# A change to a kernel

A Trainium2 kernel in raw Bass. Each change is traced through the code before it is run; then its result is given, and at the end why.

## The inputs

From the reference program:

~~~python
kernel_name = 'mk_conv_seq_d2_conv_nchw384_r4_2826e3'
~~~

The reference program's inputs, by name, type and shape:

~~~text
x: float32 [16, 96, 56, 56]
L0_conv_dw_w: float32 [96, 1, 7, 7]
L0_conv_dw_b: float32 [96]
L0_conv_ln_w: float32 [96]
L0_conv_ln_b: float32 [96]
L0_conv_w1: float32 [96, 384]
L0_conv_b1: float32 [384]
L0_conv_grn_gamma: float32 [384]
L0_conv_grn_beta: float32 [384]
L0_conv_w2: float32 [384, 96]
L0_conv_b2: float32 [96]
L1_conv_weight: float32 [96, 1, 3, 3]
L1_conv_bias: float32 [96]
~~~

## The kernel

This version passes the check below.

~~~python
from contextlib import ExitStack
import numpy as np
import concourse.bass as bass
from concourse import mybir
ALU = mybir.AluOpType
ACT = mybir.ActivationFunctionType
AX = mybir.AxisListType
F32 = mybir.dt.float32
F32R = mybir.dt.float32r
BF16 = mybir.dt.bfloat16
I32 = mybir.dt.int32
U32 = mybir.dt.uint32
NIMG, C, H, W = 16, 96, 56, 56
HID = 4 * C
HW = H * W
PAIR = 2 * W
NPAIR = H // 2
JP = NPAIR + 1
CB = 4
RUN = 4 * W
NRUN = H // 4
CR = CB * NRUN
CM = 2 * CR
NI2 = NIMG // 2
IG = 4
G = NIMG // IG
NBATCH = C // CB
NBODY = NBATCH // 2
HALO = 2
SLOTS = NPAIR + 2 * HALO
NPIX = NIMG * NPAIR
NCOL = NIMG * JP
LSTEP = 64
TW = 2 * LSTEP
LPAD = LSTEP
CH = 448
NCH = HW // CH
MT = HID // 128
FIX = 65536.0
AHEAD = ((0, 1), (2,), (3,), ())
AHEAD0 = ((), (0, 1), (2,), (3,))
LN_EPS = 1e-6
GRN_EPS = 1e-6
SQ_SPLIT = 4
SQ_WIDE = SQ_SPLIT * CH
Z_USES = ((NCH + 1) // 2, NCH // 2)
LEAD = 2
FIRST_LEAD = 3
def need(eng, sem, value):
    if isinstance(value, int) and value <= 0:
        return
    eng.wait_ge(sem, value)
def forwards(v, n):
    (part, (bank, _), (step, _)) = v.ap
    return bass.AP(tensor=v.tensor, offset=v.offset + W - 1,
                   ap=[part, [W, n], [bank, 2], [-1, W]])
def z_slot(p, t):
    return 2 * p + t % 2
def build(nc, x, dw_w, dw_b, ln_w, ln_b, w1, b1, grn_gamma, grn_beta, w2, b2, cw, cb, out):
    y_dram = nc.dram_tensor("y_scratch", (NIMG, C, H, W), F32)
    z_dram = nc.dram_tensor("z_scratch", (NIMG, C, H, W), F32)
    st_dram = nc.dram_tensor("stats_scratch", (NIMG, HW), F32)
    KA, KC = 4, 2
    lines_a = nc.dram_tensor("lines_a", (LPAD + C * TW * KA + TW + LPAD,), F32)
    lines_c = nc.dram_tensor("lines_c", (LPAD + C * TW * KC + TW + LPAD,), BF16)
    with ExitStack() as ctx:
        def sb(name, shape, dt=F32):
            return ctx.enter_context(nc.sbuf_tensor(name, shape, dt))
        def sem(name):
            return ctx.enter_context(nc.semaphore(name))
        ident = sb("ident", [128, 128])
        ones = sb("ones", [128, 128])
        halves = sb("halves", [128, MT])
        bias_a = sb("bias_a", [TW, C])
        bias_c = sb("bias_c", [TW, C])
        rk = sb("rk", [TW, C])
        ck = sb("ck", [TW, C])
        w1h = sb("w1h", [C, HID], F32R)
        w1l = sb("w1l", [C, HID], F32R)
        b1t = sb("b1t", [128, MT])
        b1g = sb("b1g", [128, MT])
        w2r = sb("w2r", [128, MT, C])
        w2s = sb("w2s", [128, 2, MT, C])
        gam = sb("gam", [128, MT])
        bet = sb("bet", [128, MT])
        lnw = sb("lnw", [C, 1])
        lnb = sb("lnb", [C, 1])
        b2c = sb("b2c", [C, 1])
        cvec = sb("cvec", [C, 1])
        ss = sb("ss", [128, 2, MT, 2])
        ss3 = sb("ss3", [128, MT])
        gx = sb("gx", [128, MT])
        gsum = sb("gsum", [128, 1])
        gden = sb("gden", [128, 1])
        grec = sb("grec", [128, 1])
        gnx = sb("gnx", [128, MT])
        gsc = sb("gsc", [128, MT])
        ARENA, ARENA_R = 28672, 18816
        arena = sb("arena", [128, ARENA])
        arena_r = sb("arena_r", [128, ARENA_R], F32R)
        class Carve:
            def __init__(self, region, limit):
                self.region, self.limit, self.at = region, limit, 0
            def __call__(self, parts, *dims):
                size = int(np.prod(dims))
                v = self.region[0:parts, self.at:self.at + size]
                self.at += size
                assert self.at <= self.limit, self.at
                if len(dims) > 1:
                    names = "abcdef"[:len(dims)]
                    v = v.rearrange(f"p ({' '.join(names)}) -> p {' '.join(names)}",
                                    **{n: d for n, d in zip(names[1:], dims[1:])})
                return v
        conv, conv_r = Carve(arena, ARENA), Carve(arena_r, ARENA_R)
        xin = conv(CM, 2, NI2, RUN)
        toep = conv(PAIR, 2, CB, KA * TW)
        toep_h = conv_r(PAIR, 2, CB, KA * TW)
        toep_l = conv_r(PAIR, 2, CB, KA * TW)
        xt_h = conv_r(PAIR, 2, CB, SLOTS, NIMG)
        xt_l = conv_r(PAIR, 2, CB, SLOTS, NIMG)
        yt = conv(TW, 2, NI2, 2, 2, CB * NRUN)
        ost = conv(CM, 2, NI2, RUN)
        m2 = conv(TW, NPIX)
        dev = conv(TW, NPIX)
        dsq = conv(TW, 2, NPIX)
        rstd = conv(TW, NPIX)
        var = conv(TW, NPIX)
        root = conv(TW, NPIX)
        rstd_in = conv(TW, NPIX)
        res1 = conv(IG * NPAIR, G * PAIR)
        wa = conv(C, 49)
        wc = conv(C, 9)
        wc1 = conv(C, 9)
        wc2 = conv(C, 9)
        wc3 = conv(C, 9)
        la = conv(C, KA * TW)
        lc = conv(C, KC * TW)
        w1r = conv(C, HID)
        w1g = conv(C, HID)
        lcb = conv(C, KC * TW // 2).bitcast(BF16)
        zrow = conv(1, TW + LPAD)
        bq = [conv(TW, C) for _ in range(3)]
        toep_b = toep[:, 0, 0:2].rearrange("p c n -> p (c n)").bitcast(BF16).rearrange("p (s c n) -> p s c n", s=2, c=CB)
        mlp, mlp_r = Carve(arena, ARENA), Carve(arena_r, ARENA_R)
        yraw = mlp_r(C, 2, HW).bitcast(F32)
        rb = mlp_r(C, 2, HW).bitcast(F32)
        yh = mlp_r(C, HW)
        yl = mlp_r(C, HW)
        hid0 = mlp(128, MT, HW)
        ct = mlp(C, 2, CH)
        xr = mlp(C, HW)
        rt = mlp(C, 2, CH).bitcast(I32)
        zt = mlp(C, 4, CH)
        sqd = mlp(128, SQ_WIDE // 2).bitcast(BF16)
        hid = [hid0, mlp(128, MT, HW)]
        sqv = mlp(128, SQ_WIDE)
        BANK = 512
        psum = ctx.enter_context(nc.psum_tensor("psum", [128, 8, BANK], F32))
        bank = [psum[:, i, :] for i in range(8)]
        p_in, p_conv = bank[0:2], bank[2:4]
        p_back = {"a": [psum[:, 4:6, :]], "c": [psum[:, 4:6, :], psum[:, 6:8, :]]}
        mean = bank[6][:, 0:NPIX]
        p_stat = psum[:, 0:2, :]
        p_h, p_o = bank[0:3], bank[6:8]
        vt = [b[0:C, 0:CH] for b in bank[3:5]]
        dt = bank[5][0:C, 0:CH]
        p_grn = [b[:, CH:CH + MT] for b in p_o]
        small_in = sem("small_in")
        c_in = sem("c_in")
        bias_in = sem("bias_in")
        dw_in = sem("dw_in")
        t_first = [sem(f"t_first{k}") for k in range(CB)]
        consts = sem("consts")
        prep = sem("prep")
        dve_chain = sem("dve_chain")
        halo = sem("halo")
        lines_made = sem("lines_made")
        lines_out = sem("lines_out")
        w1_made = sem("w1_made")
        b1_mm = sem("b1_mm")
        b1_made = sem("b1_made")
        stages = {k: {n: sem(f"{k}_{n}") for n in ("x0", "x1", "t0", "t1", "st0", "st1", "th", "tl", "tin", "xh", "xt",
                                                   "conv", "yt", "ytd", "back", "out")} for k in "ac"}
        wel = sem("wel")
        tables_turn = sem("tables_turn")
        m2_done = sem("m2_done")
        c_early = [sem(f"c_early{b}") for b in range(2)]
        var_ready = sem("var_ready")
        root_ready = sem("root_ready")
        stat_in = sem("stat_in")
        stat_t = sem("stat_t")
        stat_rows = sem("stat_rows")
        stat_out = sem("stat_out")
        y_in = [sem("y_in0"), sem("y_in1")]
        x_in = [sem(f"x_in{t}") for t in range(NCH)]
        r_in = [sem("r_in0"), sem("r_in1")]
        r_first = sem("r_first")
        t_in = [[sem(f"t_in{p}_{t}") for t in range(NCH)] for p in range(2)]
        scale_done = sem("scale_done")
        yh_ready = sem("yh_ready")
        yn_ready = sem("yn_ready")
        xc_ready = sem("xc_ready")
        h_done = sem("h_done")
        gelu_done = sem("gelu_done")
        sq_act = sem("sq_act")
        sq_dve = sem("sq_dve")
        ss_ready = sem("ss_ready")
        gx_ready = sem("gx_ready")
        gsum_done = sem("gsum_done")
        grn_step = sem("grn_step")
        w2_ready = sem("w2_ready")
        o_done = sem("o_done")
        v_ready = sem("v_ready")
        r_ready = sem("r_ready")
        d_ready = sem("d_ready")
        z_ready = sem("z_ready")
        z_out = [sem(f"z_out{i}") for i in range(4)]
        def tile_group(v, p, s, h):
            return v[:, p, :, HALO + h:HALO + NPAIR:2, IG * s:IG * s + IG]
        def bank_group(s, h):
            return p_in[s % 2][0:PAIR, IG * CR * h:IG * CR * (h + 1)].rearrange("p (i c m) -> p c m i", i=IG, c=CB)
        def rows_group(p, s):
            i = IG // 2 * s
            return ost[:, p, i:i + IG // 2, :].rearrange("p i (n r w) -> p (i n) r w", r=2, w=W)
        def evicted(eng, S, b, s):
            if S is stages["a"]:
                need(eng, S["yt"], CB * b + s + 1)
            elif s == CB - 1:
                need(eng, S["ytd"], b + 1)
            else:
                need(eng, S["yt"], (CB - 1) * b + s + 1)
        def bodies(eng, body, peeled=1):
            for it in range(peeled):
                body(it, it == 0, False)
            with eng.Fori(peeled, NBODY - 1) as it:
                body(it, False, False)
            body(NBODY - 1, False, True)
        def steps(eng, step):
            step(0, 0)
            step(1, 1)
            step(2, 0)
            with eng.Fori(1, (NIMG - 2) // 2) as q:
                step(2 * q + 1, 1)
                step(2 * q + 2, 0)
            step(NIMG - 1, 1)
            step(NIMG, 0)
        x_v = x.rearrange("b c h w -> b c (h w)")
        y_v = y_dram.ap().rearrange("b c h w -> b c (h w)")
        z_v = z_dram.ap().rearrange("b c h w -> b c (h w)")
        out_v = out.rearrange("b c h w -> b c (h w)")
        NSMALL = 8
        def by_vector(i, m, part):
            return isinstance(i, int) and (i == 0 and (part == 0 or m == 0) or i == NIMG - 1 and part == 1 and m == 0)
        V_FIRST, V_LAST = MT + 1, 1
        def act_squares(i, m, part):
            if isinstance(i, int) and i == 0:
                return max(m - 1, 0)
            n = 2 * MT * i - V_FIRST + MT * part + m
            return n - V_LAST if isinstance(i, int) and i == NIMG - 1 and part == 1 and m > 0 else n
        block = ctx.enter_context(nc.Block())
        @block.sync
        def _(sp):
            def load_rows(S, src, b, s):
                rows_of = src.rearrange("(i g) c (m t) -> g (c m) i t", g=2, t=RUN)
                for g in range(2):
                    sp.dma_start(xin[CR * g:CR * g + CR, s, :, :], rows_of[g][bass.ds(b * CR, CR)]).then_inc(S[f"x{s}"], 16)
            sp.dma_start(wa, dw_w.rearrange("c o h w -> c (o h w)")).then_inc(dw_in, 16)
            def half_rows(g):
                sp.dma_start(xin[CR * g:CR * g + CR, 0, :, :],
                             x_v.rearrange("(i g) c (m t) -> g (c m) i t", g=2, t=RUN)[g][0:CR]).then_inc(stages["a"]["x0"], 16)
            half_rows(0)
            def store_lines(lines, made, zrow, kt):
                end = LPAD + C * TW * kt
                sp.dma_start(lines.ap()[LPAD:end].rearrange("(c n) -> c n", c=C), made).then_inc(lines_out, 16)
                sp.dma_start(lines.ap()[0:LPAD].rearrange("(o n) -> o n", o=1), zrow[:, 0:LPAD]).then_inc(lines_out, 16)
                sp.dma_start(lines.ap()[end:end + TW + LPAD].rearrange("(o n) -> o n", o=1), zrow).then_inc(lines_out, 16)
            sp.wait_ge(lines_made, 1)
            store_lines(lines_a, la, zrow, KA)
            half_rows(1)
            sp.wait_ge(lines_out, 3 * 16)
            def load_tables(S, lines, kt, buf, b, s):
                for r in range(2):
                    shifted = bass.AP(tensor=lines, offset=b * (CB * kt * TW) + LPAD + r * LSTEP - (W - 1),
                                      ap=[[1, W], [kt * TW, CB], [1, kt * TW]])
                    sp.dma_start(buf[W * r:W * r + W, s, :, 0:kt * TW], shifted).then_inc(S[f"t{s}"], 16)
            def tables_a(b, s):
                need(sp, stages["a"]["tl"], CB * (b - 1))
                load_tables(stages["a"], lines_a, KA, toep, b, s)
            def tables_c(b, s):
                need(sp, stages["c"]["th"], b - 1)
                load_tables(stages["c"], lines_c, KC, toep_b, b, s)
            def conv_transfers(S, src, dst, tables, lag):
                runs_of = dst.rearrange("(i g) c (m t) -> g (c m) i t", g=2, t=RUN)
                def store(b, s):
                    sp.wait_ge(S["out"], G * b + G)
                    for g in range(2):
                        sp.dma_start(runs_of[g][bass.ds(b * CR, CR)], ost[CR * g:CR * g + CR, s, :, :]).then_inc(S[f"st{s}"], 16)
                def body(it, first, last):
                    for s in range(2):
                        b = 2 * it + s
                        if not (last and s == 1) and not (isinstance(b, int) and b == 0):
                            need(sp, S["tin"], G * b)
                            load_rows(S, src, b + 1, 1 - s)
                            tables(b + 1, 1 - s)
                        if not (isinstance(b, int) and b < lag):
                            store(b - lag, (s + lag) % 2)
                bodies(sp, body, 2)
                for b in range(NBATCH - lag, NBATCH):
                    store(b, b % 2)
            for k in range(CB):
                for r in range(2):
                    shifted = bass.AP(tensor=lines_a, offset=k * (KA * TW) + LPAD + r * LSTEP - (W - 1), ap=[[1, W], [1, KA * TW]])
                    sp.dma_start(toep[W * r:W * r + W, 0, k, :], shifted).then_inc(t_first[k], 16)
            load_rows(stages["a"], x_v, 1, 1)
            tables_a(1, 1)
            for dst, src in ((w1r, w1),
                             (w2r[:, :, :], w2.rearrange("(t p) c -> p t c", p=128))):
                sp.dma_start(dst, src).then_inc(small_in, 16)
            conv_transfers(stages["a"], x_v, y_v, tables_a, 2)
            sp.wait_ge(lines_made, 2)
            store_lines(lines_c, lcb, zrow.bitcast(BF16)[:, 0:TW + LPAD], KC)
            for s in range(2):
                sp.wait_ge(stages["a"][f"st{s}"], 32 * NBODY)
            sp.wait_ge(lines_out, 6 * 16)
            def load_y(i, p):
                sp.dma_start(yraw[:, p, :], y_v[i]).then_inc(y_in[p], 16)
            def load_next(i, p, t):
                need(sp, scale_done, NCH * (i - 2) + t + 1)
                cols = slice(CH * t, CH * t + CH)
                sp.dma_start(yraw[:, p, cols], y_v[i][:, cols]).then_inc(t_in[p][t], 16)
                sp.dma_start(rb[:, p, cols], st_dram.ap().rearrange("(i o) t -> i o t", o=1)[i][:, cols].to_broadcast([C, CH])).then_inc(t_in[p][t], 16)
            def load_x(i, t):
                need(sp, v_ready, NCH * (i - 1) + t + 1)
                sp.dma_start(xr[:, CH * t:CH * t + CH], x_v[i][:, CH * t:CH * t + CH]).then_inc(x_in[t], 16)
            def store_z(i, p, t):
                sp.wait_ge(z_ready, NCH * i + t + 1)
                sp.dma_start(z_v[i][:, CH * t:CH * t + CH], zt[:, z_slot(p, t), :]).then_inc(z_out[z_slot(p, t)], 16)
            def step(i, p, more_y=True, more_x=True):
                for t in range(NCH):
                    if more_y:
                        load_next(i + 2, p, t)
                    store_z(i - 1, 1 - p, t)
                    if more_x:
                        load_x(i, t)
            load_y(0, 0)
            sp.wait_ge(r_in[0], 16)
            load_y(1, 1)
            for t in range(NCH):
                load_x(0, t)
            for t in range(NCH):
                load_next(2, 0, t)
            step(1, 1)
            step(2, 0)
            with sp.Fori(1, (NIMG - 4) // 2) as q:
                step(2 * q + 1, 1)
                step(2 * q + 2, 0)
            step(NIMG - 3, 1)
            step(NIMG - 2, 0, more_y=False)
            step(NIMG - 1, 1, more_y=False)
            def first_rows(b, i0, i1, done):
                rows_of = z_v.rearrange("(i g) c (m t) -> g (c m) i t", g=2, t=RUN)
                for g in range(2):
                    sp.dma_start(xin[CR * g:CR * g + CR, b, i0:i1, :], rows_of[g][CR * b:CR * b + CR][:, i0:i1]).then_inc(done, 16)
            sp.wait_ge(o_done, NCH * (NIMG - 1))
            for k in range(4):
                sp.wait_ge(z_out[k], 16 * Z_USES[k % 2] * (NIMG // 2 - 1))
            for b in range(2):
                first_rows(b, 0, NI2 - 1, c_early[b])
                tables_c(b, b)
            step(NIMG, 0, more_y=False, more_x=False)
            for k in range(4):
                sp.wait_ge(z_out[k], 16 * Z_USES[k % 2] * NIMG // 2)
            for b in range(2):
                first_rows(b, NI2 - 1, NI2, stages["c"][f"x{b}"])
            conv_transfers(stages["c"], z_v, out_v, tables_c, 3)
            for s in range(2):
                sp.wait_ge(stages["c"][f"st{s}"], 32 * NBODY)
        @block.gpsimd
        def _(pool):
            pool.memset(ident[:, :], 0.0).then_inc(prep, 1)
            pool.iota(rk[:, :].bitcast(I32), pattern=[[1, C]], base=1, channel_multiplier=0).then_inc(prep, 1)
            pool.memset(ones[:, :], 1.0).then_inc(consts, 1)
            pool.memset(halves[:, :], 0.5).then_inc(prep, 1)
            pool.wait_ge(prep, 3)
            pool.affine_select(out=ident[:, :], in_=ident[:, :], compare_op=ALU.not_equal, fill=1.0,
                               base=0, pattern=[[-1, 128]], channel_multiplier=1).then_inc(consts, 1)
            pool.wait_ge(consts, 2)
            A = stages["a"]
            pool.wait_ge(halo, 1)
            def table_low(b, s, p):
                pool.wait_ge(A["th"], CB * b + s + 1)
                need(pool, A["conv"], CB * (b - 2) + s + 1)
                pool.tensor_tensor(toep_l[:, p, s, :], toep[:, p, s, :], toep_h[:, p, s, :].bitcast(F32), ALU.subtract).then_inc(A["tl"], 1)
            for s in range(CB):
                table_low(0, s, 0)
            def add(it, first, last):
                for k in range(2 * CB):
                    p, s = divmod(k, CB)
                    b = 2 * it + p
                    n = CB * b + s
                    if not (last and p == 1):
                        for q in (AHEAD0 if first and p == 0 else AHEAD)[s]:
                            table_low(b + 1, q, 1 - p)
                    pool.wait_ge(wel, 3 * n + 3)
                    need(pool, m2_done, n)
                    pool.tensor_tensor(m2, m2, dsq[:, k % 2, :], ALU.add).then_inc(m2_done, 1)
            bodies(pool, add)
            pool.wait_ge(stages["a"]["conv"], C)
            def low(i, p, t):
                n = NCH * i + t
                pool.wait_ge(yh_ready, n + 1)
                need(pool, h_done, MT * (n + 1 - NCH))
                pool.tensor_tensor(yl[:, CH * t:CH * t + CH], ct[:, (t + p) % 2, :], yh[:, CH * t:CH * t + CH].bitcast(F32),
                                   ALU.subtract).then_inc(yn_ready, 1)
            def step(i, p):
                fixed = isinstance(i, int)
                for t in range(NCH):
                    if t == (2 if fixed and i == 0 else NCH - 1) and not (fixed and i == NIMG):
                        pool.wait_ge(ss_ready, i + 1)
                        pool.tensor_tensor(gx[:, :], ss3[:, :], halves[:, :], ALU.pow).then_inc(gx_ready, 1)
                    if not (fixed and i >= NIMG - 1):
                        low(i + 1, 1 - p, t)
            for t in range(NCH):
                low(0, 0, t)
            steps(pool, step)
            pool.wait_ge(h_done, MT * NCH * NIMG)
            for v in (xt_h, xt_l):
                for slots in (slice(0, HALO), slice(HALO + NPAIR, SLOTS)):
                    pool.memset(v[:, :, :, slots, :].bitcast(F32), 0.0).then_inc(halo, 1)
            S = stages["c"]
            def tables(it, first, last):
                for p in range(2):
                    b = 2 * it + p
                    pool.wait_ge(S[f"t{p}"], 16 * (b - p) + 32)
                    need(pool, S["conv"], CB * (b - 1))
                    pool.sem_inc(tables_turn, 1)
                    pool.wait_ge(halo, 5)
                    pool.tensor_copy(toep_h[:, p, :, 0:KC * TW], toep_b[:, p]).then_inc(S["th"], 1)
            bodies(pool, tables)
        @block.tensor
        def _(pe):
            pe.wait_ge(consts, 2)
            def bias_products():
                pe.wait_ge(small_in, 16 * NSMALL)
                pe.wait_ge(w1_made, 1)
                for t in range(MT):
                    nc.tensor.matmul(bank[7][:, t:t + 1], w1r[:, 128 * t:128 * t + 128], lnb[:, :], start=True, stop=True)
                nc.tensor.matmul(bank[7][0:C, LSTEP:LSTEP + HID], ones[0:C, 0:C], w1g, start=True, stop=True)
                for t in range(MT):
                    mm = nc.tensor.matmul(bank[7][0:C, 8:9], w2r[:, t, :], bet[:, t:t + 1], start=(t == 0), stop=(t == MT - 1))
                mm.then_inc(b1_mm, 1)
            def conv_stage(S, kt, slot0, parts, between=None):
                def tin(b, s, p):
                    n = G * b + s
                    if S is stages["c"] and isinstance(b, int) and b < 2:
                        if s == 0:
                            pe.wait_ge(c_early[b], 32)
                        if s == G - 1:
                            pe.wait_ge(S[f"x{b}"], 32)
                    elif s == 0:
                        pe.wait_ge(S[f"x{p}"], 16 * (b - p) + 32)
                    need(pe, S["xt"], n - 1)
                    for h in range(2):
                        for i in range(IG // 2):
                            at = CM * (IG // 2 * h + i)
                            mm = nc.tensor.transpose(p_in[s % 2][0:PAIR, at:at + CM],
                                                     xin[:, p, IG // 2 * s + i, PAIR * h:PAIR * h + PAIR], ident[0:CM, 0:CM])
                    mm.then_inc(S["tin"], 1)
                def convolve(b, s, p, then_back):
                    n = CB * b + s
                    if S is stages["a"]:
                        pe.wait_ge(S["th"], n + 1)
                    channel = n
                    if s == 0:
                        if S is stages["c"]:
                            pe.wait_ge(S["th"], b + 1)
                        pe.wait_ge(S["xt"], G * b + G)
                    if s >= 2:
                        evicted(pe, S, b, s - 2)
                    elif not (isinstance(b, int) and b == 0):
                        evicted(pe, S, b - 1, s + 2)
                    todo = [(k, w, v) for k in range(kt) for w, v in parts]
                    for n, (k, w, v) in enumerate(todo):
                        if then_back and n == len(todo) - 1:
                            back_waits(b - 1, s)
                        if w is toep_l and k == 0:
                            pe.wait_ge(S["tl"], channel + 1)
                        mm = nc.tensor.matmul(p_conv[s % 2][:, 0:NCOL], w[:, p, s, TW * k:TW * k + TW],
                                              v[:, p, s, slot0 + k:slot0 + k + JP, :].rearrange("p j i -> p (j i)"),
                                              start=(n == 0), stop=(n == len(todo) - 1))
                    mm.then_inc(S["conv"], 1)
                outs = p_back["a" if S is stages["a"] else "c"]
                def back_waits(b, s):
                    if s == 0:
                        if S is stages["c"]:
                            evicted(pe, S, b, CB - 2)
                        evicted(pe, S, b, CB - 1)
                    need(pe, S["out"], G * b + s + 1 - len(outs))
                    if between and isinstance(b, int) and (b, s) == (0, 1):
                        pe.wait_ge(b1_made, 2)
                def back(b, s, p):
                    for n in range(IG):
                        i, h = divmod(n, 2)
                        i += IG // 2 * s
                        for r in range(2):
                            q = LSTEP * (1 - r)
                            mm = nc.tensor.transpose(outs[s % len(outs)][0:CM, 1 - r, W * n:W * n + W],
                                                     yt[q:q + W, p, i, (h + 1 - r) % 2].rearrange("p g m -> p (g m)"),
                                                     ident[q:q + W, q:q + W])
                    mm.then_inc(S["back"], 1)
                for s in range(G):
                    tin(0, s, 0)
                def body(it, first, last):
                    for p in range(2):
                        b = 2 * it + p
                        if between and first and p == 1:
                            between()
                        for s in range(G):
                            if not (last and p == 1):
                                for q in (AHEAD0 if first and p == 0 else AHEAD)[s]:
                                    tin(b + 1, q, 1 - p)
                            convolve(b, s, p, not (first and p == 0))
                            if not (first and p == 0):
                                back(b - 1, s, 1 - p)
                bodies(pe, body)
                for s in range(G):
                    back_waits(NBATCH - 1, s)
                    back(NBATCH - 1, s, 1)
            conv_stage(stages["a"], KA, 0, ((toep_h, xt_h), (toep_h, xt_l), (toep_l, xt_h)), bias_products)
            pe.wait_ge(stages["a"]["out"], C)
            pe.wait_ge(stat_in, 1)
            for g in range(G):
                for r in range(2):
                    a = LSTEP * (1 - r)
                    mm = nc.tensor.transpose(p_stat[0:IG * NPAIR, 1 - r, W * g:W * g + W],
                                             rstd_in[a:a + W, IG * NPAIR * g:IG * NPAIR * (g + 1)], ident[a:a + W, a:a + W])
            mm.then_inc(stat_t, 1)
            def up(i, p, t):
                pe.wait_ge(yn_ready, NCH * i + t + 1)
                for m in range(MT):
                    need(pe, gelu_done, MT * (NCH * i + t) + m + 1 - MT)
                    w, cols = slice(128 * m, 128 * m + 128), slice(CH * t, CH * t + CH)
                    nc.tensor.matmul(p_h[m][:, 0:CH], w1h[:, w], yh[:, cols], start=True, stop=False)
                    nc.tensor.matmul(p_h[m][:, 0:CH], w1h[:, w], yl[:, cols], start=False, stop=False)
                    nc.tensor.matmul(p_h[m][:, 0:CH], w1l[:, w], yh[:, cols], start=False, stop=True).then_inc(h_done, 1)
            def down(i, p, t):
                if t == 0:
                    pe.wait_ge(w2_ready, i + 1)
                need(pe, v_ready, NCH * i + t - 1)
                k = (t + p) % 2
                for m in range(MT):
                    mm = nc.tensor.matmul(p_o[k][0:C, 0:CH], w2s[:, p, m, :], hid[p][:, m, CH * t:CH * t + CH],
                                          start=(m == 0), stop=(m == MT - 1))
                mm.then_inc(o_done, 1)
            def step(i, p):
                fixed = isinstance(i, int)
                head, tail = fixed and i == 0, fixed and i == NIMG
                lead = FIRST_LEAD if fixed and i == 1 else LEAD
                for t in range(NCH + lead):
                    if t < NCH and not tail:
                        up(i, p, t)
                    if t == (1 if fixed and i == 1 else 0) and not head:
                        pe.wait_ge(gx_ready, i)
                        need(pe, v_ready, NCH * (i - 1) - 1)
                        nc.tensor.matmul(p_grn[1 - p], ones[:, :], gx[:, :], start=True, stop=True).then_inc(gsum_done, 1)
                    if t >= lead and not head:
                        down(i - 1, 1 - p, t - lead)
            steps(pe, step)
            conv_stage(stages["c"], KC, 1, ((toep_h, xt_h), (toep_h, xt_l)))
        @block.scalar
        def _(act):
            for dst, src, done in ((wc, cw.rearrange("c o h w -> c (o h w)"), c_in),
                                   (bq[0], cb.rearrange("(o c) -> o c", o=1).to_broadcast([TW, C]), c_in),
                                   (bias_a[:, :], dw_b.rearrange("(o c) -> o c", o=1).to_broadcast([TW, C]), bias_in),
                                   (b1t[:, :], b1.rearrange("(t p) -> p t", p=128), small_in),
                                   (gam[:, :], grn_gamma.rearrange("(t p) -> p t", p=128), small_in),
                                   (bet[:, :], grn_beta.rearrange("(t p) -> p t", p=128), small_in),
                                   (lnw[:, :], ln_w.rearrange("(p o) -> p o", o=1), small_in),
                                   (lnb[:, :], ln_b.rearrange("(p o) -> p o", o=1), small_in),
                                   (b2c[:, :], b2.rearrange("(p o) -> p o", o=1), small_in)):
                act.dma_start(dst, src, allow_slow_non_contiguous=True).then_inc(done, 16)
            act.wait_ge(prep, 3)
            nc.scalar.activation(gnx[:, :], halves[:, :], ACT.Identity)
            act.wait_ge(halo, 1)
            def conv_stage(S, bias, scale, rows_too):
                def xt_copy(b, s, p):
                    act.wait_ge(S["tin"], G * b + s + 1)
                    if s == 0:
                        need(act, S["conv"], CB * (b - 1))
                    for h in range(2):
                        ins = nc.scalar.activation(tile_group(xt_h, p, s, h), bank_group(s, h), ACT.Identity)
                    ins.then_inc(S["xh"], 1)
                def yt_copy(b, s, p):
                    n = CB * b + s
                    act.wait_ge(S["conv"], n + 1)
                    if isinstance(b, int) and b == 0 and s == 0 and rows_too:
                        act.wait_ge(bias_in, 16)
                    if s == 0:
                        need(act, S["back"], G * (b - 1))
                    if S is stages["a"]:
                        need(act, wel, 3 * (n - 2 * CB) + 1)
                    cols = p_conv[s % 2][:, 0:NCOL].rearrange("p (j i g) -> p i g j", i=NI2, g=2)
                    to = yt[:, p].rearrange("p i q g (c m) -> p q i g c m", c=CB)[:, :, :, :, s, :]
                    for part, q, shift in ((slice(0, TW), 1, 0), (slice(0, LSTEP), 0, 0), (slice(LSTEP, TW), 0, 1)):
                        j = q + 2 * shift
                        ins = nc.scalar.activation(to[part, q], cols[part, :, :, j:j + 2 * NRUN - 1:2], ACT.Identity,
                                                   bias=bias[part, bass.ds(n, 1)], scale=scale)
                    ins.then_inc(S["yt"], 1)
                outs = p_back["a" if S is stages["a"] else "c"]
                def out_copy(b, s, p):
                    act.wait_ge(S["back"], G * b + s + 1)
                    if s == 0:
                        need(act, S[f"st{p}"], 16 * (b - p))
                    nc.scalar.activation(rows_group(p, s), forwards(outs[s % len(outs)][0:CM], IG), ACT.Identity).then_inc(S["out"], 1)
                def table_high(b, s, p):
                    if isinstance(b, int) and b == 0:
                        act.wait_ge(t_first[s], 32)
                    elif s == 0:
                        act.wait_ge(S[f"t{p}"], 16 * (b - p) + 32 * p)
                    need(act, S["conv"], CB * (b - 2) + s + 1)
                    nc.scalar.activation(toep_h[:, p, s, :], toep[:, p, s, :], ACT.Identity).then_inc(S["th"], 1)
                for s in range(G):
                    if rows_too and s == G - 1:
                        table_high(0, 0, 0)
                    xt_copy(0, s, 0)
                if rows_too:
                    for s in range(1, CB):
                        table_high(0, s, 0)
                def body(it, first, last):
                    for p in range(2):
                        b = 2 * it + p
                        for s in range(G):
                            if not (last and p == 1):
                                for q in (AHEAD0 if first and p == 0 else AHEAD)[s]:
                                    xt_copy(b + 1, q, 1 - p)
                                    if rows_too:
                                        table_high(b + 1, q, 1 - p)
                            if rows_too or s < CB - 1:
                                yt_copy(b, s, p)
                            if rows_too and not (first and p == 0):
                                out_copy(b - 1, s, 1 - p)
                bodies(act, body)
                if rows_too:
                    for s in range(G):
                        out_copy(NBATCH - 1, s, 1)
            conv_stage(stages["a"], bias_a, 1.0, True)
            def squares(i, p, m, part):
                if by_vector(i, m, part):
                    return
                t0, t1 = ((0, SQ_SPLIT), (SQ_SPLIT, NCH))[part]
                act.wait_ge(gelu_done, MT * (NCH * i + t1 - 1) + m + 1)
                need(act, sq_act, act_squares(i, m, part))
                nc.scalar.activation(sqd[:, 0:CH * (t1 - t0)], hid[p][:, m, CH * t0:CH * t1], ACT.Square,
                                     accum_out=ss[:, p, m, part:part + 1]).then_inc(sq_act, 1)
            def with_constant(i, t):
                cols = slice(CH * t, CH * t + CH)
                act.wait_ge(x_in[t], 16 * i + 16)
                nc.scalar.activation(xr[:, cols], xr[:, cols], ACT.Identity, bias=cvec[:, 0:1], scale=FIX).then_inc(xc_ready, 1)
            act.wait_ge(var_ready, 1)
            nc.scalar.activation(root, var, ACT.Sqrt).then_inc(root_ready, 1)
            act.wait_ge(stat_rows, 1)
            act.dma_start(st_dram.ap().rearrange("(g i) (m t) -> (i m) g t", i=IG, t=PAIR),
                          res1.rearrange("p (g t) -> p g t", g=G)).then_inc(stat_out, 16)
            act.wait_ge(stat_out, 16)
            first = st_dram.ap().rearrange("(i o) t -> i o t", o=1)
            act.dma_start(rb[:, 0, 0:CH], first[0][:, 0:CH].to_broadcast([C, CH])).then_inc(r_first, 16)
            act.dma_start(rb[:, 0, CH:HW], first[0][:, CH:HW].to_broadcast([C, HW - CH])).then_inc(r_in[0], 16)
            act.dma_start(rb[:, 1, :], first[1].to_broadcast([C, HW])).then_inc(r_in[1], 16)
            def step(i, p):
                fixed = isinstance(i, int)
                tail = fixed and i == NIMG
                if not tail:
                    need(act, o_done, NCH * (i - 1))
                for t in range(NCH):
                    if not (fixed and i == 0):
                        with_constant(i - 1, t)
                    if tail:
                        continue
                    for m in range(MT):
                        n = MT * (NCH * i + t) + m
                        act.wait_ge(h_done, n + 1)
                        nc.scalar.activation(hid[p][:, m, CH * t:CH * t + CH], p_h[m][:, 0:CH], ACT.Gelu, bias=b1g[:, m:m + 1]).then_inc(gelu_done, 1)
                    if SQ_SPLIT <= t:
                        squares(i, p, t - SQ_SPLIT, 0)
                if not tail:
                    for m in range(MT):
                        squares(i, p, m, 1)
            steps(act, step)
            act.wait_ge(halo, 5)
            conv_stage(stages["c"], bias_c, -1.0 / FIX, False)
        @block.vector
        def _(dve):
            chain = [0]
            def link(ins):
                chain[0] += 1
                ins.then_inc(dve_chain, 1)
                dve.wait_ge(dve_chain, chain[0])
            def clear_halos():
                for v in (xt_h, xt_l):
                    for slots in (slice(0, HALO), slice(HALO + NPAIR, SLOTS)):
                        ins = dve.memset(v[:, :, :, slots, :].bitcast(F32), 0.0)
                return ins
            link(clear_halos())
            dve.sem_inc(halo, 1)
            dve.memset(la, 0.0)
            link(dve.memset(zrow, 0.0))
            dve.wait_ge(dw_in, 16)
            at = LSTEP - 3
            taps = la[:, at:at + 7 * LSTEP].rearrange("p (y x) -> p y x", y=7)
            dve.tensor_copy(taps[:, :, 0:7], wa.rearrange("p (y x) -> p y x", y=7)).then_inc(lines_made, 1)
            dve.memset(mean, 0.0)
            dve.memset(m2, 0.0)
            dve.memset(lc, 0.0)
            dve.wait_ge(prep, 2)
            link(dve.tensor_copy(ck[:, :], rk[:, :].bitcast(I32)))
            link(dve.reciprocal(rk[:, :], ck[:, :]))
            link(dve.tensor_scalar(ck[:, :], rk[:, :], -1.0, 1.0, ALU.mult, ALU.add))
            dve.wait_ge(c_in, 32)
            link(dve.tensor_scalar(wc1.bitcast(U32), wc.bitcast(U32), 0x7FFFFFFF, None, ALU.bitwise_and))
            link(dve.tensor_scalar(wc1, wc1, 2.0 ** -14, 1.0, ALU.max, ALU.min))
            link(dve.tensor_scalar(wc2.bitcast(U32), wc.bitcast(U32), 0x80000000, None, ALU.bitwise_and))
            link(dve.tensor_tensor(wc1.bitcast(U32), wc1.bitcast(U32), wc2.bitcast(U32), ALU.bitwise_or))
            link(dve.tensor_scalar(wc2, wc, 0.0, None, ALU.not_equal))
            link(dve.tensor_tensor(wc1, wc1, wc2, ALU.mult))
            link(dve.tensor_tensor(wc1, wc1, wc, ALU.subtract))
            link(dve.tensor_tensor(wc1, wc1, wc, ALU.add))
            link(dve.tensor_scalar(wc2, wc1, float(np.sqrt(2.0)), None, ALU.mult))
            link(dve.tensor_scalar(wc3.bitcast(U32), wc2.bitcast(U32), 0xFF800000, None, ALU.bitwise_and))
            link(dve.tensor_tensor(wc3, wc3, wc1, ALU.subtract))
            link(dve.tensor_tensor(wc3, wc3, wc1, ALU.add))
            at = LSTEP - 1
            taps = lc[:, at:at + 3 * LSTEP].rearrange("p (y x) -> p y x", y=3)
            link(dve.tensor_copy(taps[:, :, 0:3], wc3.rearrange("p (y x) -> p y x", y=3)))
            dve.tensor_copy(lcb, lc).then_inc(lines_made, 1)
            link(dve.tensor_scalar(bq[1], bq[0], FIX, FIX * 32767.0, ALU.mult, ALU.min))
            link(dve.tensor_scalar(bq[1], bq[1], -FIX * 32768.0, None, ALU.max))
            link(dve.tensor_copy(bq[2].bitcast(I32), bq[1]))
            link(dve.tensor_tensor(bq[1], bq[1], bq[2].bitcast(I32), ALU.subtract))
            link(dve.scalar_tensor_tensor(out=bq[1], in0=bq[1], scalar=0.0, in1=bq[2].bitcast(I32), op0=ALU.is_lt, op1=ALU.subtract))
            link(dve.scalar_tensor_tensor(out=bq[1], in0=bq[1], scalar=-1.0 / FIX, in1=bq[0], op0=ALU.mult, op1=ALU.subtract))
            link(dve.tensor_tensor(bias_c[:, :], bq[1], bq[0], ALU.add))
            def setup():
                dve.wait_ge(small_in, 16 * NSMALL)
                dve.tensor_scalar(w1g, w1r, lnw[:, 0:1], None, ALU.mult).then_inc(w1_made, 1)
            def finish_setup():
                dve.wait_ge(b1_mm, 1)
                dve.tensor_tensor(b1g[:, :], bank[7][:, 0:MT], b1t[:, :], ALU.add)
                link(dve.scalar_tensor_tensor(out=w1g, in0=bank[7][0:C, LSTEP:LSTEP + HID], scalar=-1.0 / C, in1=w1g, op0=ALU.mult, op1=ALU.add))
                link(dve.tensor_copy(w1h[:, :], w1g))
                dve.tensor_tensor(w1l[:, :], w1g, w1h[:, :].bitcast(F32), ALU.subtract).then_inc(b1_made, 1)
                link(dve.tensor_tensor(cvec[:, :], bank[7][0:C, 8:9], b2c[:, :], ALU.add))
                dve.tensor_scalar(cvec[:, :], cvec[:, :], FIX, None, ALU.mult).then_inc(b1_made, 1)
            A = stages["a"]
            def runs(v):
                return v.rearrange("p (a m) -> p a m", m=NRUN)
            def low_part(S, b, s, p):
                n = G * b + s
                dve.wait_ge(S["xh"], n + 1)
                for h in range(2):
                    ins = dve.tensor_tensor(tile_group(xt_l, p, s, h), bank_group(s, h), tile_group(xt_h, p, s, h).bitcast(F32), ALU.subtract)
                ins.then_inc(S["xt"], 1)
            def conv_stage(S, update, first_thing=None, between=None):
                for s in range(G):
                    low_part(S, 0, s, 0)
                def body(it, first, last):
                    for p in range(2):
                        b = 2 * it + p
                        if between and first and p == 1:
                            between()
                        for s in range(G):
                            if not (last and p == 1):
                                for q in (AHEAD0 if first and p == 0 else AHEAD)[s]:
                                    low_part(S, b + 1, q, 1 - p)
                            update(b, s, p)
                            if first_thing and first and p == 0 and s == 2:
                                first_thing()
                bodies(dve, body)
            def update(b, s, p):
                n = CB * b + s
                dve.wait_ge(A["yt"], n + 1)
                need(dve, wel, 3 * n)
                dve.tensor_tensor(runs(dev), yt[:, p].rearrange("p i q g (c m) -> p (i q g) c m", c=CB)[:, :, s], runs(mean), ALU.subtract).then_inc(wel, 1)
                dve.wait_ge(wel, 3 * n + 1)
                dve.scalar_tensor_tensor(out=mean, in0=dev, scalar=rk[:, bass.ds(n, 1)], in1=mean, op0=ALU.mult, op1=ALU.add).then_inc(wel, 1)
                need(dve, m2_done, n - 1)
                dve.scalar_tensor_tensor(out=dsq[:, s % 2, :], in0=dev, scalar=ck[:, bass.ds(n, 1)], in1=dev, op0=ALU.mult, op1=ALU.mult).then_inc(wel, 1)
            conv_stage(A, update, setup, finish_setup)
            dve.wait_ge(wel, 3 * C)
            dve.wait_ge(m2_done, C)
            dve.tensor_scalar(var, m2, 1.0 / C, LN_EPS, ALU.mult, ALU.add).then_inc(var_ready, 1)
            def in_order(to, v):
                to = to.rearrange("p (i g m h) -> p h i g m", i=NI2, g=2, h=2)
                v = v.rearrange("p (i q g m) -> p q i g m", i=NI2, q=2, g=2)
                for second in range(2):
                    part = slice(LSTEP * second, LSTEP * second + LSTEP)
                    for h in range(2):
                        ins = dve.tensor_copy(to[part, h], v[part, (h + second) % 2])
                return ins
            dve.wait_ge(root_ready, 1)
            link(dve.reciprocal(rstd, root))
            link(dve.tensor_tensor(dsq[:, 0, :], rstd, rstd, ALU.mult))
            link(dve.tensor_tensor(dsq[:, 0, :], dsq[:, 0, :], var, ALU.mult))
            link(dve.tensor_scalar(dsq[:, 0, :], dsq[:, 0, :], -0.5, 1.5, ALU.mult, ALU.add))
            link(dve.tensor_tensor(rstd, rstd, dsq[:, 0, :], ALU.mult))
            in_order(rstd_in, rstd).then_inc(stat_in, 1)
            dve.wait_ge(stat_t, 1)
            dve.tensor_copy(res1.rearrange("p (g h w) -> p g h w", g=G, h=2), forwards(p_stat[0:IG * NPAIR], G)).then_inc(stat_rows, 1)
            def scale(i, p, t):
                if isinstance(i, int) and i < 2:
                    if t == 0:
                        dve.wait_ge(y_in[p], 16)
                    if i == 0 and t == 0:
                        dve.wait_ge(r_first, 16)
                    else:
                        dve.wait_ge(r_in[p], 16)
                else:
                    dve.wait_ge(t_in[p][t], 16 * (i - p))
                need(dve, yn_ready, NCH * i + t - 1)
                k = (t + p) % 2
                dve.tensor_tensor(ct[:, k, :], yraw[:, p, CH * t:CH * t + CH], rb[:, p, CH * t:CH * t + CH], ALU.mult).then_inc(scale_done, 1)
            def high(i, p, t):
                dve.wait_ge(scale_done, NCH * i + t + 1)
                need(dve, h_done, MT * (NCH * (i - 1) + t + 1))
                dve.tensor_copy(yh[:, CH * t:CH * t + CH], ct[:, (t + p) % 2, :]).then_inc(yh_ready, 1)
            def normalise(i, p, t):
                for stage in (scale, high):
                    stage(i, p, t)
            vector_squares = [0]
            def squares(i, p, m, part):
                t0, t1 = ((0, SQ_SPLIT), (SQ_SPLIT, NCH))[part]
                dve.wait_ge(gelu_done, MT * (NCH * i + t1 - 1) + m + 1)
                need(dve, sq_dve, vector_squares[0])
                v = hid[p][:, m, CH * t0:CH * t1]
                dve.scalar_tensor_tensor(out=sqv[:, 0:CH * (t1 - t0)], in0=v, scalar=1.0, in1=v, op0=ALU.mult, op1=ALU.mult,
                                         accum_out=ss[:, p, m, part:part + 1]).then_inc(sq_dve, 1)
                vector_squares[0] += 1
            def grn_sums(i, p):
                if isinstance(i, int) and i in (0, NIMG - 1):
                    dve.wait_ge(sq_dve, vector_squares[0])
                dve.wait_ge(sq_act, act_squares(i, MT, 1))
                dve.tensor_reduce(ss3[:, :], ss[:, p, :, :], AX.X, ALU.add).then_inc(ss_ready, 1)
            def grn_scale(i, p):
                n = 5 * i
                dve.wait_ge(gsum_done, i + 1)
                dve.tensor_reduce(gsum[:, :], p_grn[p], AX.X, ALU.add).then_inc(grn_step, 1)
                dve.wait_ge(grn_step, n + 1)
                dve.tensor_scalar(gden[:, :], gsum[:, :], 1.0 / HID, GRN_EPS, ALU.mult, ALU.add).then_inc(grn_step, 1)
                dve.wait_ge(grn_step, n + 2)
                dve.reciprocal(grec[:, :], gden[:, :]).then_inc(grn_step, 1)
                dve.wait_ge(grn_step, n + 3)
                dve.scalar_tensor_tensor(out=gnx[:, :], in0=gx[:, :], scalar=grec[:, 0:1], in1=gam[:, :], op0=ALU.mult, op1=ALU.mult).then_inc(grn_step, 1)
                dve.wait_ge(grn_step, n + 4)
                dve.tensor_scalar(gsc[:, :], gnx[:, :], FIX, FIX, ALU.mult, ALU.add).then_inc(grn_step, 1)
                dve.wait_ge(grn_step, n + 5)
                for m in range(MT):
                    ins = dve.tensor_scalar(w2s[:, p, m, :], w2r[:, m, :], gsc[:, m:m + 1], None, ALU.mult)
                ins.then_inc(w2_ready, 1)
            def residual(i, p, t):
                n = NCH * i + t
                dve.wait_ge(o_done, n + 1)
                dve.wait_ge(xc_ready, n + 1)
                dve.tensor_tensor(vt[(t + p) % 2], xr[:, CH * t:CH * t + CH], p_o[(t + p) % 2][0:C, 0:CH], ALU.add).then_inc(v_ready, 1)
            def nearest(i, p, t):
                k = (t + p) % 2
                dve.wait_ge(v_ready, NCH * i + t + 1)
                dve.tensor_scalar(rt[:, k, :], vt[k], -FIX * 32768.0, FIX * 32767.0, ALU.max, ALU.min).then_inc(r_ready, 1)
            def above(i, p, t):
                k = (t + p) % 2
                dve.wait_ge(r_ready, NCH * i + t + 1)
                dve.tensor_tensor(dt, vt[k], rt[:, k, :], ALU.subtract).then_inc(d_ready, 1)
            def floor_of(i, p, t):
                k = (t + p) % 2
                dve.wait_ge(d_ready, NCH * i + t + 1)
                need(dve, z_out[z_slot(p, t)], 8 * Z_USES[t % 2] * (i - p) + 16 * (t // 2))
                dve.scalar_tensor_tensor(out=zt[:, z_slot(p, t), :], in0=dt, scalar=0.0, in1=rt[:, k, :],
                                         op0=ALU.is_lt, op1=ALU.subtract).then_inc(z_ready, 1)
            def step(i, p):
                fixed = isinstance(i, int)
                head, tail = fixed and i == 0, fixed and i == NIMG
                ahead = not (fixed and i >= NIMG - 1)
                if head:
                    for t in range(1, NCH):
                        normalise(0, 0, t)
                    normalise(1, 1, 0)
                    for m in range(MT):
                        squares(0, 0, m, 0)
                    normalise(1, 1, 1)
                    squares(0, 0, 0, 1)
                    grn_sums(0, 0)
                    normalise(1, 1, 2)
                    return
                if fixed and i == 1:
                    grn_scale(0, 0)
                    for t in range(3, NCH):
                        normalise(1, 1, t)
                else:
                    grn_scale(i - 1, 1 - p)
                    for stage in (residual, nearest, above, floor_of):
                        stage(i - 2, p, NCH - 1)
                for t in range(NCH):
                    last_image = fixed and i == NIMG - 1
                    if t == NCH - 1 and not tail:
                        if last_image:
                            squares(i, p, 0, 1)
                        grn_sums(i, p)
                    for norm, rnd in ((scale, residual), (high, nearest), (None, above), (None, floor_of)):
                        if norm and ahead:
                            norm(i + 1, 1 - p, t)
                        if t > 0:
                            rnd(i - 1, 1 - p, t - 1)
                if tail:
                    for stage in (residual, nearest, above, floor_of):
                        stage(i - 1, 1 - p, NCH - 1)
            normalise(0, 0, 0)
            steps(dve, step)
            S = stages["c"]
            def out_copy(b, s, p):
                dve.wait_ge(S["back"], G * b + s + 1)
                if s == 0:
                    need(dve, S[f"st{p}"], 16 * (b - p))
                dve.tensor_copy(rows_group(p, s), forwards(p_back["c"][s % 2][0:CM], IG)).then_inc(S["out"], 1)
            def yt_copy(b, p):
                s = CB - 1
                n = CB * b + s
                dve.wait_ge(S["conv"], n + 1)
                need(dve, S["back"], G * (b - 1))
                cols = p_conv[s % 2][:, 0:NCOL].rearrange("p (j i g) -> p i g j", i=NI2, g=2)
                to = yt[:, p].rearrange("p i q g (c m) -> p q i g c m", c=CB)[:, :, :, :, s, :]
                for part, q, shift in ((slice(0, TW), 1, 0), (slice(0, LSTEP), 0, 0), (slice(LSTEP, TW), 0, 1)):
                    j = q + 2 * shift
                    ins = dve.tensor_scalar(to[part, q], cols[part, :, :, j:j + 2 * NRUN - 1:2], -1.0 / FIX, bias_c[part, bass.ds(n, 1)],
                                            ALU.mult, ALU.add)
                ins.then_inc(S["ytd"], 1)
            def last_batch(b, s, p):
                if s == CB - 1:
                    yt_copy(b, p)
                if not (isinstance(b, int) and b == 0):
                    out_copy(b - 1, s, 1 - p)
            conv_stage(S, last_batch)
            for s in range(G):
                out_copy(NBATCH - 1, s, 1)
_INS = ["x", "L0_conv_dw_w", "L0_conv_dw_b", "L0_conv_ln_w", "L0_conv_ln_b", "L0_conv_w1", "L0_conv_b1",
        "L0_conv_grn_gamma", "L0_conv_grn_beta", "L0_conv_w2", "L0_conv_b2", "L1_conv_weight", "L1_conv_bias"]
def kernel(**inputs):
    import numpy as _np
    import concourse.bacc as _bacc
    from concourse import mybir as _mybir
    from concourse.bass_utils import run_bass_kernel_spmd as _run
    nc = _bacc.Bacc("TRN2", target_bir_lowering=False, num_devices=1)
    arrays, args = {}, []
    for name in _INS:
        a = _np.ascontiguousarray(inputs[name])
        arrays[f"in_{name}_dram"] = a
        args.append(nc.dram_tensor(f"in_{name}_dram", a.shape, _mybir.dt.from_np(a.dtype), kind="ExternalInput").ap())
    args.append(nc.dram_tensor("out_0_dram", (NIMG, C, H, W), F32, kind="ExternalOutput").ap())
    build(nc, *args)
    r = _run(nc, [arrays], core_ids=[0])
    return r.results[0]["out_0_dram"]
~~~

## The check

Each version is built for the chip and then run in the instruction-level simulator with its race detector on. The run must end, and the outputs must be finite and agree with the reference within bounds. A version can fail by a data race, a semaphore race, a deadlock, NaN or inf, wrong values, a read of memory that it has not written, or a refusal by the build. The simulator fills memory that was never written with NaN and refuses most reads of bytes that still belong to an earlier tile.

## Change 1, to the kernel above

~~~diff
--- before.py
+++ after.py
@@ -45,6 +45,7 @@
 SQ_WIDE = SQ_SPLIT * CH
 Z_USES = ((NCH + 1) // 2, NCH // 2)
 LEAD = 2
+WARM = (50, 58, 25)
 FIRST_LEAD = 3
 def need(eng, sem, value):
     if isinstance(value, int) and value <= 0:
@@ -440,6 +441,9 @@
         @block.tensor
         def _(pe):
             pe.wait_ge(consts, 2)
+            def keep_warm(passes):
+                for _ in range(passes):
+                    nc.tensor.matmul(bank[7][:, 0:HID], w1h[:, 0:128], w1h[:, :], start=True, stop=True)
             def bias_products():
                 pe.wait_ge(small_in, 16 * NSMALL)
                 pe.wait_ge(w1_made, 1)
@@ -509,6 +513,8 @@
                                                      ident[q:q + W, q:q + W])
                     mm.then_inc(S["back"], 1)
                 for s in range(G):
+                    if S is stages["c"] and s == 2:
+                        keep_warm(WARM[2])
                     tin(0, s, 0)
                 def body(it, first, last):
                     for p in range(2):
@@ -527,6 +533,7 @@
                     back_waits(NBATCH - 1, s)
                     back(NBATCH - 1, s, 1)
             conv_stage(stages["a"], KA, 0, ((toep_h, xt_h), (toep_h, xt_l), (toep_l, xt_h)), bias_products)
+            keep_warm(WARM[0])
             pe.wait_ge(stages["a"]["out"], C)
             pe.wait_ge(stat_in, 1)
             for g in range(G):
@@ -535,6 +542,7 @@
                     mm = nc.tensor.transpose(p_stat[0:IG * NPAIR, 1 - r, W * g:W * g + W],
                                              rstd_in[a:a + W, IG * NPAIR * g:IG * NPAIR * (g + 1)], ident[a:a + W, a:a + W])
             mm.then_inc(stat_t, 1)
+            keep_warm(WARM[1])
             def up(i, p, t):
                 pe.wait_ge(yn_ready, NCH * i + t + 1)
                 for m in range(MT):
~~~

### Trace

1. Hunks in order.
 - `WARM = (50, 58, 25)`: constants only.
 - `keep_warm(passes)`: PE matmuls from `w1h` (SBUF) into `bank[7][:, 0:HID]`, columns 0 to 383, with no semaphore.
 - In `conv_stage`, `if S is stages["c"] and s == 2: keep_warm(WARM[2])`: 25 passes before `tin(0, 2, 0)`.
 - `keep_warm(WARM[0])`: 50 passes after stage a, before the `stages["a"]["out"]` wait.
 - `keep_warm(WARM[1])`: 58 passes after `stat_t`, before the `up`/`down` steps.

2. Operand legality. The stationary operand is `w1h[:, 0:128]`, [96,128] F32R; the moving one is [96,384] F32R; the output is [128,384] fp32, 1536 bytes of a 2 KiB bank. `up` already uses `w1h` as stationary with F32R moving data. `start=True, stop=True` makes each pass its own group. Legal.

3. Is `w1h` written before the first read? DVE does `link(dve.tensor_copy(w1h[:, :], w1g))`, then two increments of `b1_made`. PE waits `pe.wait_ge(b1_made, 2)` in `back_waits` at (b, s) = (0, 1) of stage a, well before site 0. `w1h` is its own tensor, not in an arena, and is not rewritten. This closes for all three sites.

4. Site 0, bank 7. Its earlier users are `bias_products` (PE) and `finish_setup` (DVE reads for `b1g`, `w1g`, `cvec`). The `cvec` read is linked before the second `b1_made` increment, which PE has awaited. Stage a's `p_back` is banks 4 and 5, `p_conv` 2 and 3, `p_in` 0 and 1, and `mean` is bank 6. Nobody else touches bank 7 here.

5. Site 1. `p_stat` is banks 0 and 1, which DVE may be reading; bank 7 is not among them. The next writers of bank 7 are PE's own `p_grn[1]` and `p_o[1]`, and matmuls complete in program order by the Trainium skill's TensorE page. DVE reads them only after `gsum_done` or `o_done`. Clean.

6. Site 2. The preceding PE work is `step(16, 0)`, whose downs are for image 15 with p = 1. `down` uses `k = (t + p) % 2`: t=4 gives k=1 (bank 7), t=5 gives bank 6, t=6 gives bank 7. So the last result, tile 6, sits in bank 7, partitions 0 to 95, columns 0 to 447. DVE reads it in `residual(15, 1, 6)` after `o_done >= 112`.

7. Question: what has PE awaited by site 2 that implies this read is over? `down(15, 1, 6)` waits `v_ready >= 105 + 6 - 1 = 110`, covering tiles 0 to 4 of image 15. Tiles 5 and 6 remain outstanding. Then:
 - `tin(0,0)`: `c_early[0] >= 32`, and `need(xt, -1)`, dropped.
 - `tin(0,1)`: `need(xt, 0)`, dropped.
 - then `keep_warm(25)`.
 - only afterwards `tin(0,2)`: `xt >= 1`.

8. Could `c_early[0]` carry the order? SP issues `first_rows` after `o_done >= 105` and `z_out` totals of 7 images per parity (images 0 to 13), and after step 15's stores, which need `z_ready` up to 105. All of that concerns image 14 or earlier. Image 15's stores come in SP's `step(NIMG, 0, ...)`, after `first_rows`. Nothing there waits for v_ready 112.

9. Could `xt` have protected it? DVE signals `xt` = 1 in stage c's `low_part(0, 0)`, queued behind `residual(15, 1, 6)`, so `xt >= 1` would order bank 7. The new matmuls precede that wait. The existing back transposes into banks 6 and 7 come long after it.

10. Timing. After `down(15, 1, 6)` PE needs only eight transposes before writing bank 7. DVE in its tail runs residual, nearest, above and floor for tile 5, each chained by semaphores, then residual for tile 6. `c_early` was requested much earlier, and may already be satisfied. The write and the read therefore can overlap; the Trainium skill's PSUM page says TensorE writing a bank and quadrant that VectorE reads is a collision, and the hardware does not arbitrate. If the write lands first, tile 6 also becomes `w1h` products.

11. Remaining reads: `vt` is banks 3 and 4, `dt` bank 5, so they are untouched. The new matmuls increment nothing, so semaphore counts and progress are unchanged.

12. Sites 0 and 1 hold. Site 2 writes bank 7 with no order against DVE's last `residual` read, on every schedule. The forecast is a race in PSUM; wrong values would come only as its consequence.

Verdict before the run: it fails with a data race (chance of passing: 4 in 100).

### Result

The version failed with a data race.

~~~text
PsumBankConflict: PSUM bank conflict (core 0): DVE READ(psum) and the earlier PE WRITE(psum) both use PSUM bank 7, partitions 0-31, and nothing orders them: the earlier instruction is PE instruction #3818 and engine DVE is only synchronized with PE instructions through #3787.
Prior Instruction I-3335 :  PE Matmult out=[dt.float32@psum_set+3584:[[4096, 128], [1, 384]]] in=[dt.float32r@w1h_set:[[384, 96], [1, 384]], dt.float32r@w1h_set:[[384, 96], [1, 128]]] start_tensor_calc=True stop_tensor_calc=True tile_size=(128, 128) tile_position=(0, 0) 
Current Instruction I-6672 : DVE TensorTensor wait:S[xc_ready]>=112 out=[dt.float32@psum_set+2048:[[4096, 96], [1, 448]]] in=[dt.float32@arena_set+12992:[[28672, 96], [1, 448]], dt.float32@psum_set+3584:[[4096, 96], [1, 448]]] op=AluOpType.add  update:S[v_ready]++1
~~~

## Trying a fix

Steps 7 to 10 found this fault. The PE Matmult I-3335 is PE instruction #3818, a `keep_warm(WARM[2])` pass; DVE's I-6672, waiting for `xc_ready` 112, is `residual(15, 1, 6)`, synchronized with PE only through #3787. PE must await `v_ready` 112 before these passes.

~~~diff
--- before.py
+++ after.py
@@ -515,4 +515,5 @@
                 for s in range(G):
                     if S is stages["c"] and s == 2:
+                        pe.wait_ge(v_ready, NCH * NIMG)
                         keep_warm(WARM[2])
                     tin(0, s, 0)
~~~

`residual` increments `v_ready` once per tile, 7 * 16 = 112 in all, and the last increment comes from the read in the message. The wait therefore orders every pass at this site after it. That residual needs only `o_done` 112, from matmuls PE has already issued, and `xc_ready` 112 from ACT, so no cycle arises. Later users of bank 7 are PE's back transposes and DVE reads behind `back`. A hidden second fault is the small remaining risk. Chance of passing: 95 in 100.

The patched version passed the check.

The run confirms the missing order; the patched version was not run on a chip. Waiting for `v_ready` 112 cures it, giving up the passes' overlap with DVE's last residuals. "needs only `o_done` 112" is false: `floor_of(15, 1, 5)` precedes that residual and waits for `z_out[3]`, still without a cycle. "PE must await" is too strong: placing the passes after `tin(0, 2, 0)`, behind `xt` >= 1, would also order them.

## Why change 1 failed

The Trainium skill's PSUM page gives the rule: two engines on one bank and quadrant must be ordered. Before the change, PE's first write to bank 7 in stage c was a back transpose, long behind `xt` >= 1, which DVE gives after its last residual.

A chip would be exposed too: the page reports PSUM_COLLISION and wrong reads on overlap, and a warm write landing first would replace columns 0 to 383.

The trace in hindsight. The forecast was right. Steps 6, 7 and 9 decide it.

Step 10's "`c_early` was requested much earlier" is a guess and overstated. SP issues those loads after `z_ready` 105, which `floor_of(14, 0, 6)` gives near the start of DVE's own tail step, about five tiles before `v_ready` 110. How closely the accesses fall in time is not shown; the missing order needs no timing. Its "tile 6 also becomes `w1h` products" holds only for columns 0 to 383: the passes leave columns 384 to 447 alone.

The patched version keeps all three sites on bank 7, which supports steps 4 and 5.

To carry over. When filler matmuls are added, name the last access by another engine, read or write, to the PSUM bank and quadrants they write, and check that a wait already passed by PE covers that access, not one that comes later. Check as well that the next access by another engine is ordered after them.
